# A change to a kernel

A Trainium2 kernel in raw Bass. Each change is traced through the code before it is run; then its result is given, and at the end why.

## The inputs

The reference program's inputs, by name, type and shape:

~~~text
x: float32 [8, 64, 128, 128]
L0_conv_ds_w3: float32 [4, 64, 64, 3, 3]
L0_conv_ds_b3: float32 [4, 64]
L0_conv_ds_w1: float32 [4, 64, 64]
L0_conv_ds_b1: float32 [4, 64]
L0_conv_kg_w1: float32 [8, 16]
L0_conv_kg_b1: float32 [8]
L0_conv_kg_w2: float32 [144, 8]
L0_conv_kg_b2: float32 [144]
L0_conv_lk_filter: float32 [16, 16, 13, 13]
L0_conv_fus_w: float32 [64, 64]
L0_conv_fus_b: float32 [64]
L0_conv_fin_w: float32 [64, 64]
L0_conv_fin_b: float32 [64]
L1_conv_w3: float32 [64, 64, 3, 3]
L1_conv_b3: float32 [64]
L1_conv_w5: float32 [64, 64, 5, 5]
L1_conv_b5: float32 [64]
L1_conv_wr: float32 [64, 10, 1, 1]
L1_conv_br: float32 [64]
~~~

## The kernel

This version passes the check below. Parts that the changes do not touch are left out, as marked.

~~~python
from contextlib import ExitStack
import numpy as np
import concourse.bass as bass
from concourse import mybir
F32 = mybir.dt.float32
F32R = mybir.dt.float32r
ALU = mybir.AluOpType
ACT = mybir.ActivationFunctionType
AX = mybir.AxisListType
P = 128
B, C, H, W = 8, 64, 128, 128
ATT = 16
# ... lines 13 to 16 left out
NPAIR = H // 2
NPB, NCB = 7, 4
DYN = [(pb, cb) for pb in (2, 3, 4) for cb in (1, 2)]
ND = len(DYN)
NSTAT = NPB * NCB - ND
SIDE = {1: 64, 2: 32, 3: 16}
# ... lines 23 to 28 left out
class Steps:
# ... lines 30 to 33 left out
    def done(self, ins):
        ins.then_inc(self.sem, 1)
# ... lines 36 to 39 left out
    def at(self, eng, image, n):
        eng.wait_ge(self.sem, self.per * image + n)
def conv_kernel(nc, x, w3t, w1t, w1, b3, b1, kgw1t, kgb1, kgw2, kgb2, lkt, fus, fusb, fint, finb,
# ... lines 43 to 45 left out
    with ExitStack() as ctx:
        def sb(name, shape, dt=F32, stack=ctx):
            return stack.enter_context(nc.sbuf_tensor(name, shape, dt))
        def sem(name, stack=ctx):
# ... lines 50 to 56 left out
        ps_edge = psum("ps_edge", [P, 512])
        ps_more = psum("ps_more", [P, 512])
        lk_h = sb("lk_h", [P, NPB, NCB, P], F32R)
        lk_l = sb("lk_l", [P, NPB, NCB, P], F32R)
# ... lines 61 to 89 left out
        stat = sb("stat", [P, 16, 6])
# ... lines 91 to 93 left out
        with ExitStack() as st:
# ... lines 95 to 141 left out
            with nc.Block() as block:
# ... lines 143 to 162 left out
                def _(pool):
# ... lines 164 to 166 left out
                    for k, (pb, dr, dc) in enumerate(pieces):
# ... lines 168 to 170 left out
                        pool.tensor_tensor(lk_l[:, pb, :, q:q + ATT], src, lk_h[:, pb, :, q:q + ATT].bitcast(F32),
                                           ALU.subtract).then_inc(s_lo, 1)
                @block.scalar
                def _(act):
                    act.wait_ge(s_lks, 16 * 8)
                    for pb, dr, dc in pieces:
                        src = lks[:, 2 * pb - dr + 1, 3 - dc:16 - dc:4, :]
                        q = slot(dr, dc) * ATT
                        act.activation(lk_h[:, pb, :, q:q + ATT], src, ACT.Identity).then_inc(s_hi, 1)
                    for pb, dr, dc in pieces:
                        if pb in (2, 3, 4):
                            q, t = slot(dr, dc) * ATT, (pb - 2) * 2
                            act.activation(lk_base[:, t:t + 2, q:q + ATT], lks[:, 2 * pb - dr + 1, 3 - dc:16 - dc:4, :]
                                           [:, 1:3, :], ACT.Identity).then_inc(s_lo, 1)
                @block.vector
                def _(dve):
# ... lines 187 to 257 left out
                    dve.tensor_tensor(idt_l[:, :, :], idt[:, :, :], idt_h[:, :, :].bitcast(F32),
                                      ALU.subtract).then_inc(s_cp, 1)
                @block.tensor
                def _(pe):
# ... lines 262 to 271 left out
                    for lv in range(LEVELS):
                        mm = pe.matmul(ps_q[:, 1, 0:1], fin_s[:, :, :], fusb_s[:, :], start=False,
                                       stop=(lv == LEVELS - 1))
                    mm.then_inc(s_mm, 1)
        def product(pe, o, wh, wl, xh, xl, first, last):
            pe.matmul(o, wh, xh, start=first, stop=False, skip_group_check=True)
            pe.matmul(o, wh, xl, start=False, stop=False, skip_group_check=True)
            return pe.matmul(o, wl, xh, start=False, stop=last, skip_group_check=True)
        def large_filter(pe, o, fh, fl, p0, np_, nq, between):
            tiles = [(pb, cb) for pb in range(NPB) for cb in range(NCB) if (pb, cb) not in DYN] + DYN
            for k, (pb, cb) in enumerate(tiles):
# ... lines 283 to 285 left out
                mm = product(pe, o, lk_h[:, pb, cb, :], lk_l[:, pb, cb, :], fh[v], fl[v],
# ... lines 287 to 307 left out
        DSTEPS = 6
# ... lines 309 to 334 left out
        def chain_pooled(pe, image, parts, s_sum, s_chain):
# ... lines 336 to 338 left out
            for lv, n in parts:
                mm = pe.matmul(ps_chain[0:ATT, k:k + n], w1a[:, lv, :], rsum[:, k:k + n], start=(k == 0),
                               stop=True, skip_group_check=True)
                k += n
            mm.then_inc(s_chain, 1)
# ... lines 344 to 348 left out
        def chain_taps(pe, image, n, s_hdn, s_chain):
            pe.wait_ge(s_hdn, image + 1)
            for t in range(9):
                mm = pe.matmul(ps_chain[:, 16 + n * t:16 + n * t + n], kg2[:, t, :], hdn[:, 0:n],
                               start=(t == 0), stop=True, skip_group_check=True)
            mm.then_inc(s_chain, 1)
# ... lines 355 to 373 left out
        half = {lv: SIDE[lv] // 2 for lv in SIDE}
# ... lines 375 to 392 left out
        with ExitStack() as st:
            def s1(name):
                return sem("p1_" + name, st)
# ... lines 396 to 403 left out
            rh = sb("rh1", [P, N1, S1 + 8], F32R, stack=st)
            rl = sb("rl1", [P, N1, S1 + 8], F32R, stack=st)
            fh = sb("fh1", [P, N1 + 6, NQ1 + 4], F32R, stack=st)
            fl = sb("fl1", [P, N1 + 6, NQ1 + 4], F32R, stack=st)
            z1 = sb("z1", [P, N1, S1], stack=st)
            lh = sb("lh1", [P, 512], F32R, stack=st)
            ll = sb("ll1", [P, 512], F32R, stack=st)
# ... lines 411 to 447 left out
            dyn = Steps(s1("dyn"), DSTEPS)
            lk_f = s1("lk_f")
            l_h = s1("l_h")
            l_l = s1("l_l")
            zst = s1("zst")
            ps_lk = ps_edge
# ... lines 454 to 457 left out
            with nc.Block() as block:
                @block.sync
                def _(sp):
# ... lines 461 to 465 left out
                    sp.sem_inc(l_l, 1)
# ... lines 467 to 491 left out
                    sp.wait_ge(zst, 16 + 32 * B)
                @block.gpsimd
                def _(pool):
# ... lines 495 to 504 left out
                    def norm(i):
                        for k, (r0, r1) in enumerate(pieces):
                            pool.wait_ge(n_h, NCH * i + k + 1)
                            pool.tensor_tensor(nview(nl, r0, r1), pl1[:, r0:r1, :], nview(nh, r0, r1).bitcast(F32),
                                               ALU.subtract).then_inc(n_l, 1)
                    def body(i, last):
                        pool.wait_ge(n_l, NCH * (i + 1))
                        alone(pool)
                        for k in range(NCH):
                            pool.wait_ge(r_h, NCH * i + k + 1)
                            r = slice(8 * k, 8 * k + 8)
                            pool.tensor_tensor(rl[:, r, 2:2 + S1],
                                               rf[:, k % 2, :].rearrange("p (r c) -> p r c", c=S1),
                                               rh[:, r, 2:2 + S1].bitcast(F32), ALU.subtract).then_inc(r_l, 1)
# ... lines 519 to 546 left out
                def _(act):
                    def norm(i, k):
                        r0, r1 = pieces[k]
                        act.wait_ge(n_f, NCH * i + k + 1)
                        act.activation(nview(nh, r0, r1), pl1[:, r0:r1, :], ACT.Identity).then_inc(n_h, 1)
                    def body(i, last):
# ... lines 553 to 566 left out
                        act.wait_ge(lk_f, i + 1)
                        act.activation(lh[:, :], ps_lk[:, :], ACT.Identity).then_inc(l_h, 1)
# ... lines 569 to 587 left out
                def _(dve):
# ... lines 589 to 611 left out
                    def norm(i, k):
                        r0, r1 = pieces[k]
                        dve.tensor_scalar(pl1[:, r0:r1, :], pl1[:, r0:r1, :], coef[:, 0:1], coef[:, 1:2],
                                          ALU.subtract, ALU.mult).then_inc(n_f, 1)
# ... lines 616 to 620 left out
                    def body(i, last):
# ... lines 622 to 632 left out
                        for hf in range(2):
# ... lines 634 to 636 left out
                            dve.scalar_tensor_tensor(fl[:, p0:p0 + NB1, 1:NQ1 + 2], ps[:, :, 0:NQ1 + 1],
                                                     b1a[:, 1:2], fh[:, p0:p0 + NB1, 1:NQ1 + 2].bitcast(F32),
                                                     ALU.add, ALU.subtract).then_inc(qfree, 1)
# ... lines 640 to 651 left out
                        dve.wait_ge(l_h, i + 1)
                        dve.tensor_tensor(ll[:, :], ps_lk[:, :], lh[:, :].bitcast(F32), ALU.subtract).then_inc(l_l, 1)
# ... lines 654 to 673 left out
                    for k in range(3):
# ... lines 675 to 677 left out
                        dve.tensor_tensor(fa_l[:, k, 112:128], w1a[:, k + 1, :],
                                          fa_h[:, k, 112:128].bitcast(F32), ALU.subtract).then_inc(a_b, 1)
                    for m in range(8):
# ... lines 681 to 685 left out
                        dve.tensor_tensor(ga_l[:, o], gst[:, :], ga_h[:, o].bitcast(F32),
                                          ALU.subtract).then_inc(a_g, 1)
# ... lines 688 to 690 left out
                    for k in range(3):
# ... lines 692 to 694 left out
                        dve.tensor_tensor(w3l[:, k, :, :], stage, w3h[:, k, :, :].bitcast(F32),
                                          ALU.subtract).then_inc(a_s, 1)
# ... lines 697 to 707 left out
                def _(pe):
                    def plain(i, k):
# ... lines 710 to 713 left out
                        product(pe, ps_q[:, u % 2, :].rearrange("p (r c) -> p r c", c=S1), idt_h[:, 1, :],
                                idt_l[:, 1, :], rh[v], rl[v], True, True).then_inc(qful, 1)
                    def body(i, last):
                        for k in range(NCH):
                            pe.wait_ge(n_l, NCH * i + k + 1)
                            pe.wait_ge(mfree, NCH * i + k + 1)
                            for t in range(9):
# ... lines 721 to 723 left out
                                mm = product(pe, ps_main[:, k % 2, :].rearrange("p (r c) -> p r c", c=S1),
                                             w3h[:, 0, t, :], w3l[:, 0, t, :], vh, vl, t == 0, t == 8)
                            mm.then_inc(main, 1)
# ... lines 727 to 731 left out
                        for j, (dr, dc) in enumerate(PIX):
                            a = 112 - ATT * slot(dr, dc)
                            for hf in range(2):
                                v = (slice(hf * C, hf * C + C), slice(dr, None, 2), slice(dc, dc + 4 * NQ1 + 5, 4))
                                w = (v[0], 0, slice(a, a + P))
                                mm = product(pe, ps_q[:, 1 - hf, 0:NB1 * (NQ1 + 2)].rearrange("p (n q) -> p n q", q=NQ1 + 2),
                                             fa_h[w], fa_l[w], rh[v], rl[v], j == 0, j == 7)
                                if j == 7:
                                    mm.then_inc(qful, 1)
                        pe.wait_ge(f_z, 4 * (i + 1))
                        pe.wait_ge(l_l, i + 1)
                        between = {4: lambda: chain_hidden(pe, i, 1, 1, pooled_s, chain),
                                   10: lambda: chain_taps(pe, i, 1, hdn_s, chain),
                                   NSTAT: lambda: dyn.at(pe, i, DSTEPS)}
# ... lines 746 to 748 left out
                        large_filter(pe, ps_lk[:, :].rearrange("p (n q) -> p n q", q=NQ1), fh, fl, 0, N1, NQ1,
                                     between).then_inc(lk_f, 1)
                        plain(i, 3)
                        pe.wait_ge(l_l, i + 2)
                        for p, (dr, dc) in enumerate(PIX):
                            pe.wait_ge(qfree, Q * i + QY + p + 1)
                            o = ps_q[:, p % 2, 0:NB1 * NQ1]
                            for hf in range(2):
                                g = slice(slot(dr, dc) * P + C * (1 - hf), slot(dr, dc) * P + C * (1 - hf) + P)
                                m = slice(hf * NB1 * NQ1, (hf + 1) * NB1 * NQ1)
                                mm = product(pe, o, ga_h[:, g], ga_l[:, g], lh[:, m], ll[:, m], hf == 0, hf == 1)
                            mm.then_inc(qful, 1)
# ... lines 761 to 766 left out
                    with pe.Fori(0, B - 1) as i:
                        body(i, False)
                    body(B - 1, True)
        G = 2
        NG = B // G
        with ExitStack() as st:
            def s1(name):
                return sem("pb_" + name, st)
            order = (3, 2)
            NB = {lv: half[lv] // 2 for lv in order}
            NQ = {lv: SIDE[lv] // 4 for lv in order}
            NBQ = {lv: 2 * NB[lv] * NQ[lv] for lv in order}
            LEN = {lv: prow[lv] * plen[lv] + 2 * DIL[lv] for lv in order}
            pl = {lv: sb(f"pl{lv}", [P, G, prow[lv], SIDE[lv]], stack=st) for lv in order}
            nh = {lv: sb(f"nh{lv}", [P, G, LEN[lv]], F32R, stack=st) for lv in order}
# ... lines 782 to 797 stand in the diff
            relus = [(0, slice(j * 128, j * 128 + 128)) for j in range(G)] + [(1 - j, slice(0, 512)) for j in range(G)]
# ... lines 799 to 805 stand in the diff
            nzero = s1("nzero")
            cg_s = s1("cg_s")
            s3 = s1("s3")
            n_i = s1("n_i")
            halo = {lv: s1(f"halo{lv}") for lv in order}
            n_h, n_l = s1("n_h"), s1("n_l")
            main = s1("main")
            mfree = s1("mfree")
            r_h = s1("r_h")
            r_l = s1("r_l")
            qful, qfree = s1("qful"), s1("qfree")
            f_h, f_z = s1("f_h"), s1("f_z")
# ... lines 818 to 823 stand in the diff
            zst = s1("zst")
            def nview(a, lv):
                d, n, m = DIL[lv], prow[lv], plen[lv]
                return a[lv][:, :, d:d + n * m].rearrange("p g (r c) -> p g r c", c=m)[:, :, :, 0:SIDE[lv]]
            def tiles_of(k):
                if k == NI1 - 1:
                    return lk_mid(lk_h), lk_mid(lk_l)
                return (t[:, k % G, :, :].rearrange("p (b c) m -> p b (c m)", b=3) for t in (dt_h, dt_l))
            with nc.Block() as block:
                @block.sync
                def _(sp):
# ... lines 835 to 837 left out
                    sp.sem_inc(l_l, 2)
                    sp.sem_inc(zst, 16)
                    sp.sem_inc(z_up, 1)
                    def halos(g):
                        for k, lv in enumerate(order):
                            sp.wait_ge(n_i, NI1 * g + G * (k + 1))
                            alone(sp)
                            d, n2 = DIL[lv], half[lv]
# ... lines 846 to 851 left out
                    def store(g):
                        sp.wait_ge(qfree, 2 + Q * (g + 1))
                        alone(sp)
                        for j in range(G):
                            for r in range(2):
                                sp.dma_start(zs2.ap()[G * g + j, :, half[2] * r:half[2] * r + half[2], :],
                                             z[2][r * C:r * C + C, j, :, :]).then_inc(zst, 16)
                    sp.wait_ge(zero, 2)
# ... lines 860 to 866 left out
                def _(pool):
                    def sums3(g):
                        v = p2[:, bass.ds(G * g, G), :, :].rearrange("p g (r a) (c b) -> p g r a c b", a=2, b=2)
                        quad_sum(pool, pl[3][:, :, DIL[3]:DIL[3] + half[3], :], lambda a, b: v[:, :, :, a, :, b],
                                 p_acc, 2 * g).then_inc(s3, 1)
                    def norm(g):
                        for k, lv in enumerate(order):
                            pool.wait_ge(n_h, 2 * g + k + 1)
                            for j in range(G):
                                pool.tensor_tensor(nview(nl, lv)[:, j], pl[lv][:, j, :, :],
                                                   nview(nh, lv)[:, j].bitcast(F32), ALU.subtract).then_inc(n_l, 1)
                    def body(g, last):
                        for k, (lv, j) in enumerate(items):
                            pool.wait_ge(r_h, NI1 * g + k + 1)
                            s, (b, c) = SIDE[lv], relus[k]
                            pool.tensor_tensor(rl[lv][:, j, :, 2:2 + s],
                                               rf[:, b, c].rearrange("p (r c) -> p r c", c=s),
                                               rh[lv][:, j, :, 2:2 + s].bitcast(F32), ALU.subtract).then_inc(r_l, 1)
                        if not last:
                            pool.wait_ge(n_l, NI1 * (g + 1))
# ... lines 887 to 890 left out
                        for lv in order:
                            n, q = half[lv], NQ[lv]
                            for t in (fh[lv], fl[lv]):
                                for j in range(G):
                                    pool.memset(t[0:C, j, 3:3 + n, 1:2].bitcast(F32), 0.0).then_inc(f_z, 1)
                                    pool.memset(t[C:P, j, 3:3 + n, 1 + q:2 + q].bitcast(F32), 0.0).then_inc(f_z, 1)
                        pool.wait_ge(f_z, 8 * G * (g + 1))
                        alone(pool)
                        if not last:
                            norm(g + 1)
                    for lv in order:
# ... lines 902 to 911 stand in the diff
                    body(NG - 1, True)
                @block.scalar
                def _(act):
                    def norm(g):
                        for k, lv in enumerate(order):
                            act.wait_ge(halo[lv], 32 * G * (g + 1))
                            for j in range(G):
                                ins = act.activation(nview(nh, lv)[:, j], pl[lv][:, j, :, :], ACT.Identity)
                            ins.then_inc(n_h, 1)
                    def body(g, last):
                        for k, (lv, j) in enumerate(items):
                            act.wait_ge(main, 3 * g + (1 if lv == 3 else 2 + j))
                            act.wait_ge(r_l, 2 * G + NI1 * g + rf_used[k])
# ... lines 925 to 928 left out
                        for k, lv in enumerate(order):
                            n, q = NB[lv], NQ[lv]
                            for hf in range(2):
                                act.wait_ge(qful, Q * g + QF + 2 * k + hf + 1)
                                p0 = 3 + n * hf
                                ps = ps_q[:, hf, 0:G * n * (q + 2)].rearrange("p (g n q) -> p g n q", g=G, q=q + 2)
                                act.activation(fh[lv][:, :, p0:p0 + n, 1:q + 2], ps[:, :, :, 0:q + 1], ACT.Identity,
                                               bias=b1a[:, lv:lv + 1]).then_inc(f_h, 1)
                            if k == 0:
# ... lines 938 to 947 stand in the diff
                        body(g, False)
                    body(NG - 1, True)
                @block.vector
                def _(dve):
                    def norm(g):
                        dve.tensor_copy(cg[:, :, :, :].rearrange("p l k b -> p (l k) b"),
                                        coefs[:, :, :, :].rearrange("p l k b -> p (l k) b")[:, :, bass.ds(G * g, G)]
                                        ).then_inc(cg_s, 1)
                        dve.wait_ge(cg_s, g + 1)
                        dve.wait_ge(s3, g + 1)
                        for k, lv in enumerate(order):
                            for j in range(G):
                                dst = pl[lv][:, j, DIL[lv]:DIL[lv] + half[lv], :]
                                src = dst if lv == 3 else p2[:, bass.ds(G * g + j, 1), :, :].rearrange(
                                    "p g r c -> p (g r) c")
                                dve.tensor_scalar(dst, src, cg[:, k, 0, j:j + 1], cg[:, k, 1, j:j + 1], ALU.subtract,
                                                  ALU.mult).then_inc(n_i, 1)
                    def body(g, last):
                        for k, (lv, j) in enumerate(items):
                            dve.wait_ge(mfree, 2 * G + NI1 * g + k + 1)
                            s, (b, c) = SIDE[lv], relus[k]
                            dve.tensor_copy(rh[lv][:, j, :, 2:2 + s],
                                            rf[:, b, c].rearrange("p (r c) -> p r c", c=s)).then_inc(r_h, 1)
                        dve.wait_ge(zst, 16 + 32 * G * g)
                        for k, (lv, j) in enumerate(items):
                            dve.wait_ge(qful, Q * g + k + 1)
                            dve.tensor_copy(z[lv][:, j, :, :].rearrange("p a b -> p (a b)"),
                                            ps_q[:, k % 2, 0:half[lv] * SIDE[lv]]).then_inc(qfree, 1)
                        chain_pooled_dve(dve, g, ((3, G), (2, G)), pooled_s, chain)
                        for k, lv in enumerate(order):
                            n, q = NB[lv], NQ[lv]
                            for hf in range(2):
# ... lines 980 to 982 left out
                                v = fh[lv][:, :, p0:p0 + n, 1:q + 2].bitcast(F32)
                                for j in range(G):
                                    ins = dve.scalar_tensor_tensor(fl[lv][:, j, p0:p0 + n, 1:q + 2],
                                                                   ps[:, j, :, 0:q + 1], b1a[:, lv:lv + 1],
                                                                   v[:, j], ALU.add, ALU.subtract)
                                ins.then_inc(qfree, 1)
                            if k == 0 and not last:
                                dve.wait_ge(n_l, NI1 * (g + 1))
                                norm(g + 1)
# ... lines 992 to 1008 stand in the diff
                                u = QY + 8 * k + p
                                dve.wait_ge(qful, Q * g + u + 1)
                                if p == 0:
                                    dve.wait_ge(z_up, 1 + 2 * G * (g + k))
                                src = ps_q[:, p % 2, 0:G * n * q].rearrange("p (g n q) -> p g n q", g=G, q=q)
                                for j in range(G):
                                    v = z[lv][:, j, dr::2, dc::4]
                                    ins = dve.tensor_tensor(v, v, src[:, j], ALU.add)
                                ins.then_inc(qfree, 1)
                            dve.wait_ge(qfree, 2 + Q * g + QY + 8 * (k + 1))
                            if lv == 3:
                                for r in range(2):
                                    for j in range(G):
                                        v = z[2][:, j, r::2, :].rearrange("p a (b c) -> p a b c", c=2)
                                        zz = z[3][:, j, :, :].unsqueeze(3).to_broadcast([P, half[3], SIDE[3], 2])
                                        dve.tensor_tensor(v, v, zz, ALU.add).then_inc(z_up, 1)
                    for k, lv in enumerate(order):
                        k2 = float((H // SIDE[lv]) ** 2)
                        dve.tensor_scalar(coefs[:, k, 0, :], gn0[:, :, 0], k2, None, ALU.mult).then_inc(cf_s, 1)
                        dve.tensor_scalar(coefs[:, k, 1, :], gn0[:, :, 1], 1.0 / k2, None, ALU.mult).then_inc(cf_s, 1)
                    for lv in order:
                        for t in (nh[lv], nl[lv]):
                            dve.memset(t[:, :, :].bitcast(F32), 0.0).then_inc(nzero, 1)
                    dve.wait_ge(cf_s, 4)
                    norm(0)
                    with dve.Fori(0, NG - 1) as g:
                        body(g, False)
# ... lines 1036 to 1062 stand in the diff
                            s, d, n = SIDE[lv], DIL[lv], half[lv]
                            pe.wait_ge(n_l, NI1 * g + (G if lv == 3 else NI1))
                            pe.wait_ge(mfree, NI1 * g + (G if lv == 3 else G + 1 + j))
                            o = o.rearrange("p (g r c) -> p g r c", g=G, c=s) if lv == 3 else \
                                o.rearrange("p (r c) -> p r c", c=s)
                            sel = slice(None) if lv == 3 else j
                            for t in range(9):
                                o0 = (t // 3) * d * plen[lv] + (t % 3) * d
                                vh, vl = (a[lv][:, :, o0:o0 + n * plen[lv]].rearrange(
                                    "p g (r c) -> p g r c", c=plen[lv])[:, sel, :, 0:s] for a in (nh, nl))
                                mm = product(pe, o, w3h[:, lv - 1, t, :], w3l[:, lv - 1, t, :], vh, vl, t == 0, t == 8)
                            mm.then_inc(main, 1)
                        for k, (lv, j) in enumerate(items):
                            pe.wait_ge(r_l, 2 * G + NI1 * g + k + 1)
                            pe.wait_ge(qfree, Q * g + k + 1)
                            v = (slice(None), j, slice(None), slice(2, 2 + SIDE[lv]))
                            o = ps_q[:, k % 2, 0:half[lv] * SIDE[lv]].rearrange("p (r c) -> p r c", c=SIDE[lv])
                            product(pe, o, idt_h[:, lv, :], idt_l[:, lv, :], rh[lv][v], rl[lv][v], True,
                                    True).then_inc(qful, 1)
                        pe.wait_ge(mfree, 2 * G + NI1 * (g + 1))
                        chain_pooled(pe, g, ((3, G), (2, G)), None, chain)
                        for k, lv in enumerate(order):
                            pe.wait_ge(qfree, Q * g + QF + 2 * k + 2)
                            n, q = NB[lv], NQ[lv] + 2
                            for m, (dr, dc) in enumerate(PIX):
                                a = 112 - ATT * slot(dr, dc)
                                for hf in range(2):
                                    v = (slice(hf * C, hf * C + C), slice(None), slice(dr, None, 2),
                                         slice(dc, dc + 4 * q - 3, 4))
                                    w = (v[0], lv - 1, slice(a, a + P))
                                    mm = product(pe, ps_q[:, hf, 0:G * n * q].rearrange("p (g n q) -> p g n q", g=G, q=q),
                                                 fa_h[w], fa_l[w], rh[lv][v], rl[lv][v], m == 0, m == 7)
                                    if m == 7:
                                        mm.then_inc(qful, 1)
                                if k == 0 and m == 3:
                                    chain_hidden(pe, g, NI1, 2, pooled_s, chain)
# ... lines 1099 to 1106 stand in the diff
                            for p, (dr, dc) in enumerate(PIX):
                                pe.wait_ge(qfree, Q * g + QY + 8 * k + p + 1)
                                o = ps_q[:, p % 2, 0:G * n * q]
                                for hf in range(2):
                                    w = slice(slot(dr, dc) * P + C * (1 - hf), slot(dr, dc) * P + C * (1 - hf) + P)
                                    m = (slice(None), slice(None), slice(hf * n * q, (hf + 1) * n * q))
                                    mm = product(pe, o.rearrange("p (g n) -> p g n", g=G), ga_h[:, w], ga_l[:, w],
                                                 lh[lv][m], ll[lv][m], hf == 0, hf == 1)
                                mm.then_inc(qful, 1)
# ... lines 1116 to 1120 left out
        with ExitStack() as st:
# ... lines 1122 to 1131 left out
            fh = sb("fh0", [P, NPAIR + 6, 36], F32R, stack=st)
            fl = sb("fl0", [P, NPAIR + 6, 36], F32R, stack=st)
            xh = sb("xh", [P, 2, 5, W + 2], F32R, stack=st)
            xl = sb("xl", [P, 2, 5, W + 2], F32R, stack=st)
            rh = sb("rh0", [P, 8, W + 8], F32R, stack=st)
            rl = sb("rl0", [P, 8, W + 8], F32R, stack=st)
# ... lines 1138 to 1143 left out
            with ExitStack() as se:
# ... lines 1145 to 1151 left out
                with nc.Block() as block:
                    @block.gpsimd
                    def _(pool):
                        for t in (fh, fl):
# ... lines 1156 to 1202 left out
            lh = sb("lh0", [P, 2, 512], F32R, stack=st)
            ll = sb("ll0", [P, 2, 512], F32R, stack=st)
# ... lines 1205 to 1226 left out
            dyn = Steps(s2("dyn"), DSTEPS)
            l_h, bn = s2("l_h"), s2("bn")
# ... lines 1229 to 1248 left out
            with nc.Block() as block:
# ... lines 1250 to 1278 left out
                def _(pool):
                    def stage_a(i, w, h, t):
# ... lines 1281 to 1286 left out
                        pool.tensor_tensor(rl[:, 4 * h:4 * h + 4, 2:2 + W], rf[:, :].rearrange("p (a b) -> p a b", b=W),
                                           rh[:, 4 * h:4 * h + 4, 2:2 + W].bitcast(F32),
                                           ALU.subtract).then_inc(r_l, 1)
# ... lines 1290 to 1300 left out
                    def y_low(i, v, h):
                        pool.wait_ge(y_h, NW * i + v + 1)
                        pool.tensor_tensor(yl[:, h, :, 2:2 + W], xn1[:, :, :], yh[:, h, :, 2:2 + W].bitcast(F32),
                                           ALU.subtract).then_inc(y_l, 1)
# ... lines 1305 to 1324 left out
                def _(act):
                    def x_high(i, w, h):
# ... lines 1327 to 1329 left out
                        act.activation(xh[:, h, :, 1:1 + W], xnf[:, :, :], ACT.Identity).then_inc(x_h, 1)
# ... lines 1331 to 1344 left out
                    def y_high(i, v, h):
# ... lines 1346 to 1348 left out
                        act.activation(yh[:, h, :, 2:2 + W], xn1[:, :, :], ACT.Identity).then_inc(y_h, 1)
# ... lines 1350 to 1358 left out
                    def body(i, last):
# ... lines 1360 to 1362 left out
                        for c in range(4):
# ... lines 1364 to 1366 left out
                            act.activation(lh[:, c % 2, :], ps_main[:, c % 2, :], ACT.Identity).then_inc(l_h, 1)
# ... lines 1368 to 1377 left out
                    for h in range(2):
                        act.wait_ge(stored[h], 16 + 32 * B * NW // 2)
                @block.vector
                def _(dve):
                    def x_norm(i, w):
# ... lines 1383 to 1385 left out
                        for hp, k in ((par(1), 0), (par(0), 1)):
                            ins = dve.tensor_scalar(xnf[hp, :, :], x1[hp, bass.ds(4 * w + k, 5), :], m0[hp, 0:1],
                                                    m0[hp, 1:2], ALU.subtract, ALU.mult)
                        ins.then_inc(x_n, 1)
                    def x_low(i, w, h):
                        dve.wait_ge(x_h, NW * i + w + 1)
                        dve.tensor_tensor(xl[:, h, :, 1:1 + W], xnf[:, :, :], xh[:, h, :, 1:1 + W].bitcast(F32),
                                          ALU.subtract).then_inc(x_l, 1)
# ... lines 1394 to 1404 left out
                    def a_out(i, t):
                        dve.wait_ge(f_h, NW // 2 * i + t + 1)
                        ps = ps_pw[0][:, 0:272].rearrange("p (n q) -> p n q", q=34)
                        dve.scalar_tensor_tensor(fl[:, bass.ds(8 * t + 3, 8), 1:34], ps[:, :, 0:33], b1a[:, 0:1],
                                                 fh[:, bass.ds(8 * t + 3, 8), 1:34].bitcast(F32), ALU.add,
                                                 ALU.subtract).then_inc(qfree, 1)
# ... lines 1411 to 1430 left out
                    def low_lk(i, c):
                        dve.wait_ge(l_h, 4 * i + c + 1)
                        dve.tensor_tensor(ll[:, c % 2, :], ps_main[:, c % 2, :], lh[:, c % 2, :].bitcast(F32),
                                          ALU.subtract).then_inc(mfree, 1)
                    def add_attention(i, c):
                        for dc in range(4):
# ... lines 1437 to 1441 left out
                            dve.bn_stats(stat[:, 4 * c + dc, :], v).then_inc(bn, 1)
                    def y_norm(i, v):
                        dve.wait_ge(y_l, NW * i + v + 1)
                        dve.tensor_scalar(xn1[:, :, :], x1[:, bass.ds(4 * v, 6), :], m1[:, 0:1], m1[:, 1:2],
                                          ALU.subtract, ALU.mult).then_inc(y_n, 1)
                    def stage_c(i, v, h):
# ... lines 1448 to 1454 left out
                        for first, r, pair in ((True, 0, 0), (False, 1, 3)):
                            if (is_first(v, 1) if first else is_last(v, 1)):
                                hp = par(r)
                                dve.tensor_tensor(o[hp, pair, :], o[hp, pair, :], edge[hp, 0:W],
                                                  ALU.subtract).then_inc(o_row, 1)
                                dve.wait_ge(o_row, 2 * i + r + 1)
                        e = edge[:, W:].rearrange("p (s n) -> p n s", s=2)[:, bass.ds(4 * v, 4), :]
                        dve.tensor_tensor(o[:, :, 0:W:W - 1], o[:, :, 0:W:W - 1], e, ALU.subtract).then_inc(o_done, 1)
                        if not is_last(v, 2):
                            y_norm(i, v + 2)
                    def body(i, last):
# ... lines 1466 to 1490 left out
                        for r, pair in ((0, 1), (1, NPAIR)):
                            hp = par(r)
                            ins = dve.tensor_scalar(rowf[hp, 2:2 + W], x1[hp, pair, :], m1[hp, 0:1], m1[hp, 1:2],
                                                    ALU.subtract, ALU.mult)
                            if r == 0:
                                ins.then_inc(e_in, 1)
# ... lines 1497 to 1499 left out
                        dve.tensor_tensor(edge[:, :], ps_edge[:, 0:256], edge_b[:, :], ALU.add).then_inc(e_out, 1)
# ... lines 1501 to 1512 left out
                def _(pe):
                    def conv3(i, w, h):
# ... lines 1515 to 1517 left out
                        for blk in range(2):
                            for kx in range(3):
                                v = (slice(None), h, slice(blk, blk + 4), slice(kx, kx + W))
                                mm = product(pe, o, t3_h[:, blk, kx, :], t3_l[:, blk, kx, :], xh[v], xl[v],
                                             blk + kx == 0, blk + kx == 3)
                        mm.then_inc(main, 1)
                    def pointwise(i, t):
                        pe.wait_ge(r_l, NW * i + 2 * t + 3)
                        pe.wait_ge(qfree, Q * i + 3 * t + 1)
                        for dc in range(4):
                            v = (slice(None), slice(None), slice(dc, dc + 133, 4))
                            mm = product(pe, ps_pw[0][:, 0:272].rearrange("p (n q) -> p n q", q=34), fa_h[:, dc, :],
                                         fa_l[:, dc, :], rh[v], rl[v], dc == 0, dc == 3)
                        mm.then_inc(qful, 1)
                        for h in range(2):
                            pe.wait_ge(qfree, Q * i + 3 * t + 2 + h)
                            v = (slice(None), slice(4 * h, 4 * h + 4), slice(2, 2 + W))
                            product(pe, ps_pw[1 + h][:, :].rearrange("p (a b) -> p a b", b=W), idt_h[:, 0, :],
                                    idt_l[:, 0, :], rh[v], rl[v], True, True).then_inc(qful, 1)
# ... lines 1537 to 1540 left out
                    def attention(i, c, dcs=range(4)):
                        pe.wait_ge(mfree, 2 + MAIN * i + MB + c + 1)
                        for dc in dcs:
                            pe.wait_ge(qfree, Q * i + QY + 4 * c + dc + 2)
                            product(pe, ps_q[:, dc % 2, :], ga_h[:, dc, :], ga_l[:, dc, :], lh[:, c % 2, :],
                                    ll[:, c % 2, :], True, True).then_inc(qful, 1)
                    def conv5(i, v, h):
# ... lines 1548 to 1550 left out
                        for blk in range(3):
                            for kx in range(5):
                                a = (slice(None), h, slice(blk, blk + 4), slice(kx, kx + W))
                                mm = product(pe, o, c5_h[:, blk, kx, :], c5_l[:, blk, kx, :], yh[a], yl[a],
                                             blk + kx == 0, blk + kx == 6)
                        mm.then_inc(main, 1)
                    def border(i):
# ... lines 1558 to 1565 left out
                        for side in range(2):
# ... lines 1567 to 1571 left out
                            for r, pair in ((0, 0), (1, NPAIR - 1)):
                                hp = par(r)
                                mm = pe.matmul(ps_edge[hp, c0 + pair:c0 + pair + 1], cor_w[hp, side, :],
                                               colf[hp, side, pair + 1:pair + 2], start=False, stop=True,
                                               skip_group_check=True)
                        mm.then_inc(e_mm, 1)
# ... lines 1578 to 1617 left out
        for t, (pb, cb) in enumerate(DYN):
# ... lines 1619 to 1658 left out
~~~

## The check

Each version is built for the chip and then run in the instruction-level simulator with its race detector on. The run must end, and the outputs must be finite and agree with the reference within bounds. A version can fail by a data race, a semaphore race, a deadlock, NaN or inf, wrong values, a read of memory that it has not written, or a refusal by the build. The simulator fills memory that was never written with NaN and refuses most reads of bytes that still belong to an earlier tile.

## Change 1, to the kernel above

~~~diff
--- before.py
+++ after.py
@@ -782,16 +782,21 @@
             nl = {lv: sb(f"nl{lv}", [P, G, LEN[lv]], F32R, stack=st) for lv in order}
             rh = {lv: sb(f"rh{lv}", [P, G, half[lv], SIDE[lv] + 8], F32R, stack=st) for lv in order}
             rl = {lv: sb(f"rl{lv}", [P, G, half[lv], SIDE[lv] + 8], F32R, stack=st) for lv in order}
-            fh = {lv: sb(f"fh{lv}", [P, G, half[lv] + 6, NQ[lv] + 4], F32R, stack=st) for lv in order}
-            fl = {lv: sb(f"fl{lv}", [P, G, half[lv] + 6, NQ[lv] + 4], F32R, stack=st) for lv in order}
+            TOP = {2: 0, 3: half[2] + 3}
+            NJ = TOP[3] + half[3]
+            fjh = sb("fjh", [P, G, NJ + 6, NQ[2] + 4], F32R, stack=st)
+            fjl = sb("fjl", [P, G, NJ + 6, NQ[2] + 4], F32R, stack=st)
+            fh = {lv: fjh[:, :, TOP[lv]:TOP[lv] + half[lv] + 6, 0:NQ[lv] + 4] for lv in order}
+            fl = {lv: fjl[:, :, TOP[lv]:TOP[lv] + half[lv] + 6, 0:NQ[lv] + 4] for lv in order}
             z = {lv: sb(f"z{lv}", [P, G, half[lv], SIDE[lv]], stack=st) for lv in order}
             lh = {lv: sb(f"lh{lv}", [P, G, NBQ[lv]], F32R, stack=st) for lv in order}
             ll = {lv: sb(f"ll{lv}", [P, G, NBQ[lv]], F32R, stack=st) for lv in order}
             dt_h = sb("dt_h", [P, G, ND, P], F32R, stack=st)
             dt_l = sb("dt_l", [P, G, ND, P], F32R, stack=st)
             rf = sb("rfb", [P, 2, 512], stack=st)
-            coefs = sb("coefs", [P, 2, 2, B], stack=st)
-            cg = sb("cg", [P, 2, 2, G], stack=st)
+            flat = stat[:, :, :].rearrange("p a b -> p (a b)")
+            coefs = flat[:, 0:4 * B].rearrange("p (l k b) -> p l k b", l=2, k=2)
+            cg = flat[:, 4 * B:4 * B + 4 * G].rearrange("p (l k b) -> p l k b", l=2, k=2)
             items = [(lv, j) for lv in order for j in range(G)]
             NI1 = len(items)
             convs = [(3, None, ps_stat[:, 0:G * half[3] * SIDE[3]])] + [(2, j, ps_main[:, j, :]) for j in range(G)]
@@ -799,7 +804,9 @@
             rf_used = (0, 0, 0, G)
             QF, QY = NI1, NI1 + 4
             Q = QY + 16
-            ps_lk = {3: ps_edge, 2: ps_more}
+            ps_j = ps_edge[:, 0:G * NJ * NQ[2]].rearrange("p (g n q) -> p g n q", g=G, q=NQ[2])
+            ps_lk = {lv: ps_j[:, :, TOP[lv]:TOP[lv] + half[lv], 0:NQ[lv]] for lv in order}
+            made = [0, 1, NI1 - 1, G]
             cf_s = s1("cf")
             p_acc = s1("p_acc")
             zero = s1("zero")
@@ -818,6 +825,7 @@
             pooled_s, chain, hdn_s, ker_s = s1("pooled"), s1("chain"), s1("hdn"), s1("ker")
             dyn = Steps(s1("dyn"), NI1 * DSTEPS)
             z_up = s1("z_up")
+            dt_f = s1("dt_f")
             lk_f = s1("lk_f")
             l_h = s1("l_h")
             l_l = s1("l_l")
@@ -902,10 +910,9 @@
                         pool.memset(pl[lv][:, :, :, :], 0.0).then_inc(zero, 1)
                     pool.wait_ge(zero, 2)
                     sums3(0)
-                    for lv in order:
-                        for t in (rh[lv], rl[lv], fh[lv], fl[lv]):
-                            pool.memset(t[:, :, :, :].bitcast(F32), 0.0).then_inc(zero, 1)
-                    pool.wait_ge(zero, 10)
+                    for t in (rh[3], rl[3], rh[2], rl[2], fjh, fjl):
+                        pool.memset(t[:, :, :, :].bitcast(F32), 0.0).then_inc(zero, 1)
+                    pool.wait_ge(zero, 8)
                     norm(0)
                     with pool.Fori(0, NG - 1) as g:
                         body(g, False)
@@ -938,10 +945,10 @@
                                 chain_act(act, g, NI1, chain, hdn_s)
                         if not last:
                             norm(g + 1)
-                        for k, lv in enumerate(order):
-                            act.wait_ge(lk_f, 2 * g + k + 1)
-                            act.activation(lh[lv][:, :, :].rearrange("p g n -> p (g n)"),
-                                           ps_lk[lv][:, 0:G * NBQ[lv]], ACT.Identity).then_inc(l_h, 1)
+                        act.wait_ge(lk_f, g + 1)
+                        for lv in order:
+                            act.activation(lh[lv][:, :, :].rearrange("p g (n q) -> p g n q", q=NQ[lv]), ps_lk[lv],
+                                           ACT.Identity).then_inc(l_h, 1)
                     act.wait_ge(nzero, 4)
                     norm(0)
                     with act.Fori(0, NG - 1) as g:
@@ -992,17 +999,17 @@
                         chain_taps_dve(dve, g, NI1, chain, ker_s)
                         dve.wait_ge(ker_s, g + 1)
                         dyn.start(g)
-                        for k, (lv, j) in enumerate(items):
+                        for k in made:
                             if k == G:
-                                dve.wait_ge(lk_f, 2 * g + 1)
+                                dve.wait_ge(dt_f, g + 1)
                             dynamic_tiles(dve, dyn, kerr[:, k, :], *tiles_of(k))
                             dyn.wait(dve)
                         for k, lv in enumerate(order):
                             dve.wait_ge(l_h, 2 * g + k + 1)
-                            o = ll[lv][:, :, :].rearrange("p g n -> p (g n)")
-                            dve.tensor_tensor(o, ps_lk[lv][:, 0:G * NBQ[lv]],
-                                              lh[lv][:, :, :].rearrange("p g n -> p (g n)").bitcast(F32),
-                                              ALU.subtract).then_inc(l_l, 1)
+                            for j in range(G):
+                                o, v = (a[lv][:, j, :].rearrange("p (n q) -> p n q", q=NQ[lv]) for a in (ll, lh))
+                                ins = dve.tensor_tensor(o, ps_lk[lv][:, j], v.bitcast(F32), ALU.subtract)
+                            ins.then_inc(l_l, 1)
                         for k, lv in enumerate(order):
                             n, q = NB[lv], NQ[lv]
                             for p, (dr, dc) in enumerate(PIX):
@@ -1036,27 +1043,25 @@
                     body(NG - 1, True)
                 @block.tensor
                 def _(pe):
-                    def large(g, k):
-                        lv = order[k]
-                        n, q = half[lv], NQ[lv]
-                        pe.wait_ge(l_l, 2 * g + k + 1)
-                        o = ps_lk[lv][:, 0:G * n * q]
+                    def large(g):
+                        pe.wait_ge(l_l, 2 * g + 2)
                         still = [(pb, cb) for pb in range(NPB) for cb in range(NCB) if (pb, cb) not in DYN]
                         for m, (pb, cb) in enumerate(still):
-                            v = (slice(None), slice(None), slice(pb, pb + n), slice(cb, cb + q))
-                            product(pe, o.rearrange("p (g n q) -> p g n q", g=G, q=q), lk_h[:, pb, cb, :],
-                                    lk_l[:, pb, cb, :], fh[lv][v], fl[lv][v], m == 0, False)
-                        for j in range(G):
-                            item = G * k + j
-                            dyn.at(pe, g, DSTEPS * (item + 1))
+                            v = (slice(None), slice(None), slice(pb, pb + NJ), slice(cb, cb + NQ[2]))
+                            product(pe, ps_j, lk_h[:, pb, cb, :], lk_l[:, pb, cb, :], fjh[v], fjl[v], m == 0, False)
+                        for at, k in enumerate(made):
+                            lv, j = items[k]
+                            n, q = half[lv], NQ[lv]
+                            dyn.at(pe, g, DSTEPS * (at + 1))
                             for m, (pb, cb) in enumerate(DYN):
                                 v = (slice(None), j, slice(pb, pb + n), slice(cb, cb + q))
-                                if item == NI1 - 1:
+                                if k == NI1 - 1:
                                     wh, wl = lk_h[:, pb, cb, :], lk_l[:, pb, cb, :]
                                 else:
-                                    wh, wl = dt_h[:, item % G, m, :], dt_l[:, item % G, m, :]
-                                mm = product(pe, o[:, j * n * q:(j + 1) * n * q].rearrange("p (n q) -> p n q", q=q),
-                                             wh, wl, fh[lv][v], fl[lv][v], False, m == ND - 1)
+                                    wh, wl = dt_h[:, k % G, m, :], dt_l[:, k % G, m, :]
+                                mm = product(pe, ps_lk[lv][:, j], wh, wl, fh[lv][v], fl[lv][v], False, m == ND - 1)
+                            if k == 0:
+                                mm.then_inc(dt_f, 1)
                         mm.then_inc(lk_f, 1)
                     def body(g, last):
                         for k, (lv, j, o) in enumerate(convs):
@@ -1099,8 +1104,7 @@
                             if k == 0:
                                 chain_taps(pe, g, NI1, hdn_s, chain)
                         pe.wait_ge(f_z, 8 * G * (g + 1))
-                        large(g, 0)
-                        large(g, 1)
+                        large(g)
                         for k, lv in enumerate(order):
                             pe.wait_ge(l_l, 2 + 2 * g + k + 1)
                             n, q = NB[lv], NQ[lv]
~~~

### Trace

1. The hunks in order.
- Buffers: per-level `fh`/`fl` become views of `fjh`/`fjl`, rows placed by `TOP`, `NJ`. `coefs` and `cg` become views of `stat`.
- PSUM: `ps_lk` moves from two banks (`ps_edge`, `ps_more`) to two views of `ps_j` in `ps_edge`. `made` is a new item order.
- Semaphores: `dt_f` is new; `lk_f` goes from two increments per group to one.
- Pool: six memsets, `zero` target 8.
- ACT: one `lk_f` wait, then two 4-D activations.
- DVE: tiles made in `made` order, `dt_f` wait, `ll` written per image.
- PE: `large(g)` runs the static tiles once over 27 rows, then the dynamic tiles.

2. Shapes. `half[2]` = 16, `half[3]` = 8, `NQ[2]` = 8, `NQ[3]` = 4, G = 2. `TOP[3]` = 19 and `NJ` = 27, so `fjh` is [128, 2, 33, 12]. `fh[2]` is rows 0..21; `fh[3]` is rows 19..32, columns 0..7. Level 2 data sit in rows 3..18, level 3 data in rows 22..29. Do the levels overwrite each other? Only rows 19..21 are shared, and they are the zero halo of both: writes begin at `p0 = 3 + n * hf`, giving rows 3..18 or 22..29. The separation holds.

3. Static matmul bounds. The largest pb is 6, so rows 6..32 fit in 33; the largest cb is 3, so columns 3..10 fit in 12. The output is 2*27*8 = 432 fp32, under 512 and within one bank. Output rows 16..18, and columns 4..7 of level 3 rows, hold values nobody takes. Their inputs were memset through `fjh`/`fjl` or written as data, so no NaN enters.

4. Is every output pixel right? Level 3 output row r is joint row 19+r and reads rows 19+r+pb, which is `fh[3]` row r+pb. Its four kept columns read cb..cb+3, as before. Level 2 reads rows up to 15+6 = 21, its own halo. The values agree.

5. Accumulation. `m == 0` sets `start` for the first product over all 432 columns; the following products add. The dynamic ones use `False` into `ps_lk[lv][:, j]`, a subset already written. By the Trainium skill (PSUM), the first matmul clears the bank's bits and sets them on its columns, so the later ones add. There is no second start in the bank in this group.

6. `zero`: two `pl` memsets plus six gives 8, matching `pool.wait_ge(zero, 8)`. The store path printed waits only for 2.

7. `stat` views: `stat` holds 16*6 = 96 floats; `coefs` takes 0..31 and `cg` 32..39. Are they written before reading? `coefs` gets four `cf_s` increments, `dve.wait_ge(cf_s, 4)` precedes `norm(0)`, and `cg` is guarded by `cg_s`. The printed user of `stat`, `bn_stats`, is in a later block. Space grows by 80 floats for `fj*` and falls by 40, about 160 bytes per partition; the total cannot be formed from what is printed.

8. Dynamic tiles. `made` = [0, 1, 3, 2]; items 0 and 2 use `dt` slot 0, item 1 uses slot 1, item 3 writes `lk_mid`. PE waits `DSTEPS * (at + 1)` = 6, 12, 18, 24, in the order DVE produces. Can item 2 overwrite slot 0 while item 0 is being read? `dt_f` is attached to item 0's last matmul, and DVE waits `g + 1`: values 1, 2, ..., 4 over four groups. Matmuls complete in program order, so that is enough. There is no cycle either: item 0 needs only DVE's first tile. At the next group DVE has already passed `l_h`, which follows `lk_f`, so slots and `lk_mid` are free.

9. `large` entry. `sp.sem_inc(l_l, 2)` seeds 2, and DVE adds two per group, so `2 * g + 2` at g = 0, 1, 3 means that all earlier `ll` reads of the bank are done. ACT's reads precede those through `l_h`. PE against the readers is closed. One `lk_f` per group meets `act.wait_ge(lk_f, g + 1)`.

10. ACT against DVE on `ps_edge`. After `lk_f`, ACT issues back to back `act.activation(lh[3] ..., ps_lk[3], ...)` and `act.activation(lh[2] ..., ps_lk[2], ...)`, each raising `l_h`. DVE for k = 0 waits `l_h` at 2g+1: at g = 0 that is 1, reached when only the level 3 activation has finished. DVE then reads `ps_lk[3]`, while ACT, with no wait between its two instructions, reads `ps_lk[2]`. Before, these were `ps_edge` and `ps_more`, two tensors of [P, 512] fp32, a bank each. Now both are in one 2 KiB bank, on all 128 partitions.

11. Does anything order that pair? DVE's next wait, 2g+2, comes only before its own level 2 read; ACT waits for nothing from DVE. DVE has finished its tiles by then, since PE needed them before `lk_f`, so DVE stands at the `l_h` wait. ACT's level 2 read moves 256 elements per partition, DVE's level 3 reads 32 each. The overlap occurs in every group. The Trainium skill on PSUM states that two different engines on the same bank and quadrant collide, ScalarE read with VectorE read included, even at disjoint columns, with wrong data read.

12. Remaining places. The DVE loop over j puts `l_l` on its last instruction; the VectorE queue is strict FIFO and the two outputs are awaited by PE through `l_l`. The instruction shapes `ps_lk[lv][:, j]` and `o` are both [128, n, q]. DVE takes one PSUM and one SBUF input, a legal pair.

13. Weighing: geometry, sums, tile order and semaphore counts close. What stays open is the ACT/DVE pair on `ps_edge`, unordered in every group because the move to one bank kept a per-level `l_h` wait. It is a read against a read, so the data alone would not conflict; the fault is the bank. The forecast is that the race check reports a PSUM bank conflict there, with some doubt whether it counts two reads.

Verdict before the run: it fails with a data race (chance of passing: 40 in 100).

### Result

The version failed with a data race.

~~~text
PsumBankConflict: PSUM bank conflict (core 0): DVE READ(ps_edge) and the earlier Activation READ(ps_edge) both use PSUM bank 6, partitions 0-31, and nothing orders them: the earlier instruction is Activation instruction #209 and engine DVE is only synchronized with Activation instructions through #208.
Prior Instruction I-2640 : ACT Activation out=[dt.float32r@lh2_set:[[256, 128], [1, 256]]] in=[dt.float32@ps_edge_set:[[512, 128], [216, 2], [1, 128]], 0, 1, 0] func=ActivationFunctionType.Identity  update:S[pb_l_h]++1
Current Instruction I-2892 : DVE TensorTensor wait:S[pb_l_h]>=R[DVE_tmp_2889] out=[dt.float32r@ll3_set:[[64, 128], [1, 32]]] in=[dt.float32@ps_edge_set+152:[[512, 128], [8, 8], [1, 4]], dt.float32@lh3_set:[[64, 128], [1, 32]]] op=AluOpType.subtract 
~~~

## Trying a fix

Steps 10 and 11 found this. Activation #209 is I-2640, the 256-element level 2 read. I-2892 is DVE's level 3 read at offset 152 = 19*8, synchronized only through #208, level 3's activation. Both use bank 6. DVE's first wait must count both `l_h` increments.

~~~diff
--- before.py
+++ after.py
@@ -1006,5 +1006,5 @@
                             dyn.wait(dve)
                         for k, lv in enumerate(order):
-                            dve.wait_ge(l_h, 2 * g + k + 1)
+                            dve.wait_ge(l_h, 2 * g + 2)
                             for j in range(G):
                                 o, v = (a[lv][:, j, :].rearrange("p (n q) -> p n q", q=NQ[lv]) for a in (ll, lh))
~~~

ACT raises `l_h` twice per group, so 2g+2 is reached only after both of its reads of `ps_edge`. DVE then reads alone, and PE's next start waits for both `l_l` increments. ACT needs nothing from DVE between the two activations, so no cycle arises, and no count or space changes. The remaining risk is a second fault later in the run, in the `stat` views or a left-out line. Chance of passing: 88 in 100.

The patched version passed the check.

The passing run confirms that waiting for both `l_h` increments closes the bank conflict and that no further fault shows in this check; the patched version was not run on a chip. The patch cures the fault. It gives up DVE's level 3 read beside ACT's level 2 read, the unordered pair that was the fault. The joint bank, buffers and tile order of the change stay. The printed lines show no other place to mend.

## Why change 1 failed

The deciding rule is on the Trainium skill's PSUM page: two different engines in one bank and quadrant collide, reads against reads and disjoint columns included. Before the change the same per-level wait was safe, because level 2 lay in `ps_more`, another bank. The page reports `PSUM_COLLISION` and wrong data for such reads when they overlap on trn2; this kernel was not run on a chip.

The trace in hindsight. Steps 10 and 11 decided it, and the message settles the doubt in step 13 whether two reads count.

Step 6 is false in "The store path printed waits only for 2": `store` waits on `qfree`, and `sp.wait_ge(zero, 2)` stands after its definition, in the sync program. The sum 2 + 6 = 8 is right.

Step 11's "The overlap occurs in every group" goes beyond the lines: the pair is unordered in every group, but the run does not show that the two reads overlap in time.

Recounts hold: 27 rows, 432 outputs, 256 against 32 elements, 160 bytes. Step 7 on other users of `stat` rests partly on left-out lines; the patched version passed with those views in place.

To carry over. When a change moves results from two PSUM banks into one, recheck each wait that let one engine read or write one result while another engine still used the other; where both touch the same quadrant, disjoint columns, and reads on both sides, do not make the bank safe.
